# A change to a kernel

A Trainium2 kernel in raw Bass. Each change is traced through the code before it is run; then its result is given, and at the end why.

## The inputs

From the reference program:

~~~python
kernel_name = 'mk_cond_resid_d4_seqx_r8_0b0ad2'
~~~

The reference program's inputs, by name, type and shape:

~~~text
x: float32 [32, 32, 256]
itok_B_0_3: int32 [32]
itok_B_0_7: int32 [32]
itok_B_1_198: int32 [32]
itok_Bx257_0_4111: int32 [32, 257]
itok_B_37_3939: int32 [32]
L0_cond_W_base: float32 [256, 256]
L0_cond_Wt: float32 [256, 256]
L0_cond_A: float32 [4, 16, 256]
L0_cond_B_w: float32 [4, 256, 16]
L0_cond_Wp: float32 [256, 256]
L0_cond_scaling: float32 [4]
L1_cond_weights: float32 [8, 32, 32]
L2_cond_weights: float32 [200, 32, 32]
L3_cond_Wq: float32 [256, 256]
L3_cond_Wk: float32 [128, 256]
L3_cond_Wv: float32 [128, 256]
L3_cond_Wo: float32 [256, 256]
L3_cond_q_norm_scale: float32 [32]
L3_cond_k_norm_scale: float32 [32]
L3_cond_k_blocks: float32 [4112, 4, 16, 32]
L3_cond_v_blocks: float32 [4112, 4, 16, 32]
~~~

## The kernel

This version passes the check below. Parts that the changes do not touch are left out, as marked.

~~~python
from contextlib import ExitStack
import concourse.bass as bass
import numpy as np
from concourse import mybir
ALU = mybir.AluOpType
ACT = mybir.ActivationFunctionType
F32 = mybir.dt.float32
BF16 = mybir.dt.bfloat16
I32 = mybir.dt.int32
U32 = mybir.dt.uint32
U16 = mybir.dt.uint16
AX_X = mybir.AxisListType.X
B, T, D = 32, 32, 256
P = 128
BT = P // T
TILES = B // BT
TOK = B * T
C = D // P
E, R = 4, 16
ER = E * R
G, HH, HD = 4, 2, 32
HALF = HD // 2
KW = G * HD
QW = HH * KW
HEADS = G * HH + G
WINDOW = 128
BLOCK = 16
SLOTS = 257
LOOK = 12
BACK = WINDOW // BLOCK
RUNS = 3
NCOL = B + TILES
COLS_AT_ONCE = NCOL // 4
KEYS = WINDOW + T
STEP_W = HH * WINDOW + WINDOW
EPS = 1e-6
SCALE = float(D) ** -0.5
MASKED = -1e30
BIAS = float(1 << 17)
NONE = float(1 << 20)
MAGIC = 12582912.0
TWO_PI = (6.28125, 0.0019350051879882812, 3.019916050561552e-07)
PI_SAFE = 3.1415925
AHEAD = 5
FIRST, EACH = 16, 3
LATE = (2, 4, 5)
CONST = {}
# ... lines 48 to 54 left out
CONST_W = _at
INTS = {"lens_col": (0, NCOL), "lens_rb": (NCOL, 1), "w1_idx": (NCOL + 1, 1), "w2_idx": (NCOL + 2, 1),
        "adapter_idx": (NCOL + 3, B), "table": (NCOL + 3 + B, SLOTS)}
INTS_W = NCOL + 3 + B + SLOTS
LOW = {"Wt": (0, D), "AT": (C * D, ER), "Bo": (C * (D + ER), ER), "WpT": (C * (D + 2 * ER), D)}
LOW_W = C * (2 * D + 2 * ER)
# ... lines 61 to 63 left out
    def put(name, v):
        a, n = CONST[name]
        c[:, a:a + n] = v
# ... lines 67 to 83 left out
def mask_constants():
    t, key = np.arange(T)[:, None], np.arange(KEYS)[None]
    band = np.where((key > t) & (key <= t + WINDOW), 0.0, MASKED)
    sel = np.zeros((2, 32, B, G, T))
    sel[0] = np.eye(T)[:, None, None, :]
    sel[1] = np.eye(B)[:, :, None, None]
    return [(v.astype(np.float32).view(np.uint32) >> 16).astype(np.uint16) for v in (band, sel.reshape(64, B * P))]
def free(ap, *dims):
    return bass.AP(tensor=ap.tensor, offset=ap.offset, ap=[list(ap.ap[0])] + [list(d) for d in dims])
def dram(ap, *dims):
    return bass.AP(tensor=ap.tensor, offset=ap.offset, ap=[list(d) for d in dims])
def cond_resid_kernel(nc, ints, const, low, xT, WbT, W1T, W2, WqkvT, WoT, cache, band, select,
                      new_rows, w1_rows, w2_rows, out):
    with ExitStack() as ctx:
        def sb(name, shape, dt=F32):
            return ctx.enter_context(nc.sbuf_tensor(name, shape, dt))
        def sem(name):
            return ctx.enter_context(nc.semaphore(name))
        bank = [ctx.enter_context(nc.psum_tensor(f"bank{i}", [P, 512], F32)) for i in range(8)]
# ... lines 103 to 156 left out
        qkv = sb("qkv", [P, TILES, QW + 2 * KW])
# ... lines 158 to 161 left out
        normed = sb("normed", [P, 2 * QW])
        same = sb("same", [P, 2 * QW])
        cross = sb("cross", [P, 2 * QW])
        unread = sb("unread", [P, 1])
        hist = sb("hist", [P, B, 2 * KW])
        qbd = sb("qbd", [P, 2, HH * BT, G, T])
        Vbd = sb("Vbd", [P, 2, BT, KW])
        negmax = sb("negmax", [P, 4, HH])
        esum = sb("esum", [P, 2, BT * HH])
        rsum = sb("rsum", [P, BT * HH])
        rdiag = sb("rdiag", [P, 2, BT * HH, T])
        shared = sb("shared", [P, 8 * (HH * KEYS + STEP_W + T)])
        Pr = shared[:, 0:8 * HH * KEYS].rearrange("p (n h k) -> p n h k", n=8, h=HH)
        ring = shared[:, 8 * HH * KEYS:].rearrange("p (n k) -> p n k", n=8)
        above = shared[:, 0:NCOL * RUNS * B].rearrange("p (n j) -> p n j", n=NCOL)
        PTn = sb("PTn", [P, 2, 2 * HH * P])
        oT = sb("oT", [P, 2, HH, BT, T])
        res = sb("res", [P, 2, D])
        def cv(name, rows=slice(0, P)):
            a, n = CONST[name]
            return cst[rows, a:a + n]
        def iv(name, rows=slice(0, P)):
            a, n = INTS[name]
            return ints_sb[rows, a:a + n]
        def lv(name):
            a, n = LOW[name]
            return low_sb[:, a:a + C * n].rearrange("p (c n) -> p c n", c=C)
# ... lines 189 to 193 left out
        s_own = [sem(f"s_own{g}") for g in range(TILES)]
        s_patch = [sem(f"s_patch{b}") for b in range(B)]
        s_out = [sem(f"s_out{g}") for g in range(2)]
        z_bd, z_misc = sem("z_bd"), sem("z_misc")
        v_chain = sem("v_chain")
        g_chain, g_ang, g_rot, g_B2, g_run = map(sem, ("g_chain", "g_ang", "g_rot", "g_B2", "g_run"))
        v_look, v_ang, v_idx, v_run, v_patch, v_wb, v_zm, v_scale, v_M, v_dyn = map(sem, (
            "v_look", "v_ang", "v_idx", "v_run", "v_patch", "v_wb", "v_zm", "v_scale", "v_M", "v_dyn"))
        v_ksum, v_k, v_qsum, v_q, v_max, v_kn, v_qbd, v_vbd, v_rdiag, v_o, v_res = map(sem, (
            "v_ksum", "v_k", "v_qsum", "v_q", "v_max", "v_kn", "v_qbd", "v_vbd", "v_rdiag", "v_o", "v_res"))
        a_AW, a_C, a_x1, a_x3T, a_x3, a_kv, a_ksq, a_kroot, a_qraw, a_qsq, a_qroot, a_sin, a_near = map(sem, (
            "a_AW", "a_C", "a_x1", "a_x3T", "a_x3", "a_kv", "a_ksq", "a_kroot", "a_qraw", "a_qsq", "a_qroot", "a_sin", "a_near"))
        a_exp, a_qbd, a_step, a_ptn = map(sem, ("a_exp", "a_qbd", "a_step", "a_ptn"))
        p_look, p_AW, p_C, p_z, p_x1, p_M, p_x3T, p_x3, p_kv, p_qraw = map(sem, (
            "p_look", "p_AW", "p_C", "p_z", "p_x1", "p_M", "p_x3T", "p_x3", "p_kv", "p_qraw"))
        p_qT, p_kn, p_s, p_step, p_ptn, p_o, p_res = map(sem, ("p_qT", "p_kn", "p_s", "p_step", "p_ptn", "p_o", "p_res"))
        looked_ps = bank[0][:, 0:LOOK * NCOL].rearrange("p (j n) -> p j n", j=LOOK)
        AW_ps = bank[1][:, 0:C * ER].rearrange("p (c n) -> p c n", c=C)
        C_ps = bank[2][0:ER, 0:D]
        z_ps = [bank[3], bank[4]]
        x1_ps = [bank[5][:, 0:D], bank[6][:, 0:D], bank[7][:, 0:D]]
        M_ps = [bank[1][:, :].rearrange("p (i n) -> p i n", i=4), bank[2][:, :].rearrange("p (i n) -> p i n", i=4)]
        x3T_ps = [bank[3][:, 0:D].rearrange("p (c n) -> p c n", c=C), bank[4][:, 0:D].rearrange("p (c n) -> p c n", c=C)]
        x3_ps = [bank[3][:, 0:D], bank[4][:, 0:D]]
        kv_ps = [bank[i][:, 0:2 * KW] for i in (5, 6, 7)]
        q_ps = [bank[i][:, 0:QW] for i in (0, 1, 2)]
        S_ps = [bank[i][:, 0:HH * KEYS].rearrange("p (h k) -> p h k", h=HH) for i in (0, 1)]
        qT_ps = bank[2][:, 0:HH * P].rearrange("p (h k) -> p h k", h=HH)
        step_ps = [bank[3][:, 0:STEP_W], bank[4][:, 0:STEP_W]]
        PTn_ps = bank[5][:, 0:HH * P].rearrange("p (h k) -> p h k", h=HH)
        rsum_ps = bank[5][:, HH * P:2 * HH * P]
        O_ps = bank[6][:, 0:BT * HH * T].rearrange("p (b h t) -> p b h t", b=BT, h=HH)
        res_ps = bank[7][:, 0:D]
        kn_ps = bank[7][:, D:D + P]
        block = ctx.enter_context(nc.Block())
        @block.sync
        def _(sp):
            sp.dma_start(ints_sb[:], ints).then_inc(s_int, 16)
            sp.dma_start(low_sb[:], low).then_inc(s_low, 16)
            sp.dma_start(Wb_sb[:], WbT.rearrange("p (c n) -> p c n", c=C)).then_inc(s_wb, 16)
            for got, gathered, rows, wrote in ((s_w1g, w1_sb, w1_rows, s_w1d), (s_w2g, w2_sb, w2_rows, s_w2d)):
                sp.wait_ge(got, 16)
                sp.dma_start(rows, gathered[:]).then_inc(wrote, 16)
            sp.wait_ge(z_bd, 2)
            for rows, wrote, bd, done in ((w2_rows, s_w2d, bd2, s_bd2), (w1_rows, s_w1d, bd1, s_bd1)):
                sp.wait_ge(wrote, 16)
                for j in range(BT):
                    src = rows.rearrange("(n j) (k c) -> j k n c", j=BT, k=T)[j]
                    sp.dma_start(bd[T * j:T * j + T, :, T * j:T * j + T], src).then_inc(done, 16)
            sp.dma_start(Wo_sb[:], WoT.rearrange("p (h n) -> p h n", h=HH)).then_inc(s_wo, 16)
            new_tiles = new_rows.rearrange("(i p) n -> p i n", p=P)
            for j in range(TILES // 2):
                sp.wait_ge(v_k, j + 1)
                sp.wait_ge(a_kv, 2 * j + 2)
                sp.dma_start(new_tiles[:, 2 * j:2 * j + 2, :], qkv[:, 2 * j:2 * j + 2, QW:]).then_inc(s_new, 16)
            for i in range(TILES):
                sp.wait_ge(v_res, i + 1)
                sp.dma_start(out[P * i:P * i + P, :], res[:, i % 2, :]).then_inc(s_out[i % 2], 16)
            sp.wait_ge(s_out[0], 16 * (TILES // 2))
            sp.wait_ge(s_out[1], 16 * (TILES // 2))
        @block.gpsimd
        def _(pool):
            count = [0]
            def link(ins):
                count[0] += 1
                ins.then_inc(g_chain, 1)
                pool.wait_ge(g_chain, count[0])
            nc.gpsimd.memset(bd1[:], 0.0).then_inc(z_bd, 1)
            nc.gpsimd.memset(bd2[:], 0.0).then_inc(z_bd, 1)
            pool.wait_ge(s_int, 16)
            for rows, table, name, got in ((w1_sb, W1T, "w1_idx", s_w1g), (w2_sb, W2, "w2_idx", s_w2g)):
                nc.gpsimd.indirect_dma_start(
                    rows[:], None, table,
                    bass.IndirectOffsetOnAxis(ap=iv(name, slice(0, B)).bitcast(U32), axis=0)).then_inc(got, 16)
            pool.wait_ge(s_cst, 16)
            link(nc.gpsimd.tensor_scalar(pos[:], iv("lens_col")[:, B:NCOL], cv("t"), None, ALU.add))
# ... lines 270 to 273 left out
            nc.gpsimd.tensor_scalar(turns[:, :, 1, :], ang[:, :, 1, :], 1.0 / (2.0 * np.pi), None,
                                    ALU.mult).then_inc(g_ang, 1)
            def gather(i):
                for b in range(BT * i, BT * i + BT):
                    nc.gpsimd.indirect_dma_start(
                        hist[:, b, :], None, cache,
                        bass.IndirectOffsetOnAxis(ap=hist_idx[:, b:b + 1].bitcast(U32), axis=0)).then_inc(s_hist[i], 16)
            def within(part):
                pool.wait_ge(a_near, COLS_AT_ONCE * (part + 1))
                pool.wait_ge(v_run, 2)
                to_all = above[:, COLS_AT_ONCE * part:COLS_AT_ONCE * (part + 1), :]
                nc.gpsimd.tensor_tensor(to_all, free(run_reach[:], (0, COLS_AT_ONCE), (1, RUNS * B)), to_all,
                                        ALU.subtract).then_inc(g_run, 1)
            def patch(i):
                nc.gpsimd.indirect_dma_start(
                    qkv[:, i, QW:], None, new_rows,
                    bass.IndirectOffsetOnAxis(ap=patch_idx[:, B + i:B + i + 1].bitcast(U32), axis=0),
                    bounds_check=TOK - 1, oob_is_err=False).then_inc(s_own[i], 16)
                pool.wait_ge(s_hist[i], 16 * BT)
                for b in range(BT * i, BT * i + BT):
                    nc.gpsimd.indirect_dma_start(
                        hist[:, b, :], None, new_rows,
                        bass.IndirectOffsetOnAxis(ap=patch_idx[:, b:b + 1].bitcast(U32), axis=0),
                        bounds_check=TOK - 1, oob_is_err=False).then_inc(s_patch[b], 16)
            pool.wait_ge(g_ang, 2)
            nc.gpsimd.memset(sel_sb[64:P, :, :].bitcast(F32), 0.0).then_inc(z_misc, 1)
            pool.wait_ge(z_misc, 1)
            nc.gpsimd.memset(maskr[:].bitcast(F32), 0.0).then_inc(z_misc, 1)
            nc.gpsimd.memset(qbd[:], 0.0).then_inc(z_misc, 1)
            nc.gpsimd.memset(Vbd[:], 0.0).then_inc(z_misc, 1)
            pool.wait_ge(v_idx, 1)
            gather(0)
            within(0)
            pool.wait_ge(s_bd2, 16 * BT)
            nc.gpsimd.tensor_tensor(bd2[:], bd2[:], free(cv("ident"), (0, TILES), (1, P)), ALU.add).then_inc(g_B2, 1)
            within(1)
            pool.wait_ge(v_scale, 1)
            pool.wait_ge(a_sin, 1)
            for w in range(2):
                for table, scale, fn in ((rot_same, plus1, 0), (rot_cross, cross1, 1)):
                    nc.gpsimd.tensor_tensor(free(table[:, 0, w, :], (2 * HD, TILES), (HALF, 2), (1, HALF)),
                                            free(cossin[:, 0, fn, :], (2 * HALF, TILES), (0, 2), (1, HALF)),
                                            free(scale[:, w, :], (0, TILES), (HALF, 2), (1, HALF)), ALU.mult).then_inc(g_rot, 1)
            within(2)
            within(3)
# ... lines 319 to 328 left out
        def _(act):
# ... lines 330 to 332 left out
            act.wait_ge(p_AW, 1)
            nc.scalar.copy(AW_sb[:], AW_ps).then_inc(a_AW, 1)
            act.wait_ge(p_C, 1)
            nc.scalar.copy(C_sb[:], C_ps).then_inc(a_C, 1)
            act.wait_ge(v_ang, 1)
            nc.scalar.activation(cossin[:], ang[:], ACT.Sin).then_inc(a_sin, 1)
            act.wait_ge(v_run, 1)
            nc.scalar.activation(unread[:], eps[:], ACT.Sqrt)
            def distances(cols):
                for c in cols:
                    nc.scalar.activation(above[:, c, :], run_sum[:], ACT.Square, scale=-0.5,
                                         bias=row_of[:, c:c + 1]).then_inc(a_near, 1)
            distances(range(FIRST))
            for i in range(TILES):
                act.wait_ge(p_x1, i + 1)
                nc.scalar.copy(x1[:, i, :], x1_ps[i % 3]).then_inc(a_x1, 1)
                distances(range(FIRST + EACH * i, min(FIRST + EACH * (i + 1), NCOL)))
            def k_root(j):
                act.wait_ge(v_ksum, j + 1)
                nc.scalar.activation(root[:, 2 * j:2 * j + 2, HH * G:HEADS], ssum[:, 2 * j:2 * j + 2, HH * G:HEADS],
                                     ACT.Sqrt, scale=1.0 / HD, bias=eps[:, 0:1]).then_inc(a_kroot, 1)
            for i in range(TILES + 1):
                if i < TILES:
                    act.wait_ge(p_x3T, i + 1)
                    nc.scalar.copy(x3T[:, i, :, :], x3T_ps[i % 2]).then_inc(a_x3T, 1)
                if i >= 1:
                    j = i - 1
                    act.wait_ge(p_kv, i)
                    nc.scalar.copy(qkv[:, j, QW:], kv_ps[j % 3]).then_inc(a_kv, 1)
                    act.wait_ge(a_kv, i)
                    nc.scalar.activation(sq[:, j, 0:KW], qkv[:, j, QW:QW + KW], ACT.Square).then_inc(a_ksq, 1)
                    if j >= 2 and j % 2 == 0:
                        k_root(j // 2 - 1)
            act.wait_ge(z_misc, 4)
            act.dma_start(sel_sb[0:64, :, :].bitcast(U16), select.rearrange("p (b n) -> p b n", b=B)).then_inc(s_mask, 16)
            act.dma_start(maskr[0:T, :].bitcast(U16), band).then_inc(s_mask, 16)
            def q_root(j):
                act.wait_ge(v_qsum, j + 1)
                nc.scalar.activation(root[:, 2 * j:2 * j + 2, 0:HH * G], ssum[:, 2 * j:2 * j + 2, 0:HH * G],
                                     ACT.Sqrt, scale=1.0 / HD, bias=eps[:, 0:1]).then_inc(a_qroot, 1)
            for j in range(TILES):
                act.wait_ge(p_qraw, j + 1)
                nc.scalar.copy(qkv[:, j, 0:QW], q_ps[j % 3]).then_inc(a_qraw, 1)
                if j == 0:
                    k_root(TILES // 2 - 1)
                act.wait_ge(a_qraw, j + 1)
                nc.scalar.activation(sq[:, j, :], qkv[:, j, 0:QW], ACT.Square).then_inc(a_qsq, 1)
                act.wait_ge(p_x3, j + 1)
                nc.scalar.copy(x1[:, j, :], x3_ps[j % 2]).then_inc(a_x3, 1)
                if j == 3:
                    q_root(0)
            q_root(1)
            def step_out(m):
                act.wait_ge(p_step, m + 3)
                if m >= 6:
                    act.wait_ge(p_s, m - 5)
                if m >= 10:
                    act.wait_ge(p_o, m - 9)
                cols = slice(0 if m >= 2 else HH * WINDOW, STEP_W if m + 2 < B else HH * WINDOW)
                nc.scalar.copy(ring[:, (m + 2) % 8, cols], step_ps[m % 2][:, cols]).then_inc(a_step, 1)
            def exps(n):
                g, j = divmod(n, BT)
                act.wait_ge(v_max, n + 1)
                if n >= 8:
                    act.wait_ge(p_step, n - 3)
                    act.wait_ge(p_ptn, g - 1)
                    act.wait_ge(v_rdiag, g - 1)
                for h in range(HH):
                    nc.scalar.activation(Pr[:, n % 8, h, :], S_ps[n % 2][:, h, :], ACT.Exp, bias=negmax[:, n % 4, h:h + 1],
                                         accum_out=esum[:, g % 2, HH * j + h:HH * j + h + 1]).then_inc(a_exp, 1)
            def qbd_out(g):
                act.wait_ge(p_qT, g + 1)
                if g >= 2:
                    act.wait_ge(p_s, BT * (g - 1))
                if g == 0:
                    act.wait_ge(z_misc, 4)
                for j in range(G // 2, G):
                    rows = slice(HD * j, HD * j + HD)
                    last = nc.scalar.copy(qbd[rows, g % 2, :, j, :],
                                          bank[2][rows, 0:HH * P].rearrange("p (n t) -> p n t", t=T))
                last.then_inc(a_qbd, 1)
            def ptn_out(g):
                act.wait_ge(p_ptn, g + 1)
                if g >= 2:
                    act.wait_ge(p_o, BT * (g - 1))
                    act.wait_ge(v_o, g - 1)
                nc.scalar.copy(PTn[:, g % 2, :], bank[5][:, :]).then_inc(a_ptn, 1)
            qbd_out(0)
            q_root(2)
            q_root(3)
            step_out(-2)
            step_out(-1)
            nc.scalar.activation(unread[:], eps[:], ACT.Exp)
            for n in range(B + 7):
                g, k = divmod(n, BT)
                if n < B:
                    exps(n)
                if n < B + 2:
                    step_out(n)
                if k == 1 and 1 <= g <= TILES:
                    ptn_out(g - 1)
                if k == 2 and g + 1 < TILES:
                    qbd_out(g + 1)
        @block.vector
        def _(dve):
            count = [0]
            def link(ins):
                count[0] += 1
                ins.then_inc(v_chain, 1)
                dve.wait_ge(v_chain, count[0])
# ... lines 443 to 453 left out
            nc.vector.tensor_tensor(look_all[:], free(cv("ident"), (0, 3), (1, P)), free(looked[:], (1, 3), (0, P)),
                                    ALU.mult).then_inc(v_look, 1)
            nc.vector.tensor_tensor(look_own[:], free(cv("pick"), (0, 3), (1, 4 * TILES)),
                                    free(looked[:], (1, 3), (0, 4 * TILES)), ALU.mult).then_inc(v_look, 1)
            link(nc.vector.tensor_single_scalar(inblk[:], iv("lens_col"), BLOCK - 1, ALU.bitwise_and))
            link(nc.vector.tensor_tensor(place[:], inblk[:], cv("offset"), ALU.add))
# ... lines 460 to 473 left out
            nc.vector.tensor_copy(cross1[:, :, 0:HALF], plus1[:, :, 0:HALF])
            nc.vector.tensor_scalar(cross1[:, :, HALF:HD], plus1[:, :, HALF:HD], -1.0, None, ALU.mult).then_inc(v_scale, 1)
            dve.wait_ge(p_look, 1)
            link(nc.vector.tensor_tensor(hit[:], hit[:], looked_ps, ALU.mult))
# ... lines 478 to 493 left out
            nc.vector.scalar_tensor_tensor(out=run_reach[:], in0=run_len[:], scalar=0.25, in1=run_len[:],
                                           op0=ALU.mult, op1=ALU.mult).then_inc(v_run, 1)
            dve.wait_ge(s_wb, 16)
            for c in range(C):
                w = Wb_sb[:, c, P * c:P * c + P]
                nc.vector.tensor_tensor(w, w, cv("ident"), ALU.add).then_inc(v_wb, 1)
            link(nc.vector.tensor_scalar(mask0[:], iv("adapter_idx", slice(0, ER)), cv("adapter", slice(0, ER)),
                                         cv("scaling", slice(0, ER)), ALU.is_equal, ALU.mult))
# ... lines 502 to 506 left out
            def find(part):
                dve.wait_ge(g_run, part + 1)
                cols = slice(COLS_AT_ONCE * part, COLS_AT_ONCE * (part + 1))
                to_all = above[:, cols, :]
                link(nc.vector.scalar_tensor_tensor(
                    out=to_all, in0=to_all, scalar=0.0,
                    in1=free(run_shift[:], (0, COLS_AT_ONCE), (1, RUNS * B)), op0=ALU.is_gt, op1=ALU.mult))
                link(nc.vector.tensor_reduce(best[:, cols], to_all, AX_X, ALU.max))
# ... lines 515 to 520 left out
            def rotate(w, heads, j, steps=range(4)):
# ... lines 522 to 541 left out
                return last
            def square_sums(j, heads, first):
                two = slice(2 * j, 2 * j + 2)
                return nc.vector.tensor_reduce(ssum[:, two, first:first + heads],
                                               sq[:, two, 0:heads * HD].rearrange("p i (g d) -> p i g d", d=HD),
                                               AX_X, ALU.add)
            def k_sums(j):
                dve.wait_ge(a_ksq, 2 * j + 2)
                square_sums(j, G, HH * G).then_inc(v_ksum, 1)
            find(3)
            link(nc.vector.tensor_single_scalar(nobody[:], best[:], 0.0, ALU.is_equal))
# ... lines 553 to 556 left out
            for j in range(TILES // 2):
                k_sums(j)
                dve.wait_ge(a_kroot, j + 1)
                rotate(1, G, j).then_inc(v_k, 1)
            dve.wait_ge(z_misc, 2)
            link(nc.vector.tensor_scalar(lens_dyn[32:64, :], iv("lens_rb", slice(32, 64)), -1.0, float(WINDOW), ALU.mult, ALU.add))
            nc.vector.tensor_scalar(maskr[32:64, 0:WINDOW], cv("key", slice(32, 64)), lens_dyn[32:64, 0:1], MASKED,
                                    ALU.is_lt, ALU.mult).then_inc(v_dyn, 1)
            def q_sums(j):
                dve.wait_ge(a_qsq, 2 * j + 2)
                square_sums(j, HH * G, 0).then_inc(v_qsum, 1)
            q_sums(0)
            q_sums(1)
            dve.wait_ge(a_qroot, 1)
            rotate(0, HH * G, 0).then_inc(v_q, 1)
            def qbd_out(g):
                dve.wait_ge(p_qT, g + 1)
                if g >= 2:
                    dve.wait_ge(p_s, BT * (g - 1))
                if g == 0:
                    dve.wait_ge(z_misc, 4)
                for j in range(G // 2):
                    rows = slice(HD * j, HD * j + HD)
                    last = nc.vector.tensor_copy(qbd[rows, g % 2, :, j, :],
                                                 bank[2][rows, 0:HH * P].rearrange("p (n t) -> p n t", t=T))
                last.then_inc(v_qbd, 1)
            def new_keys_out(g):
                dve.wait_ge(p_kn, g + 1)
                if g >= 2:
                    dve.wait_ge(p_s, BT * (g - 1))
                first = BT * g % 8
                nc.vector.tensor_copy(ring[:, first:first + BT, STEP_W:],
                                      kn_ps.rearrange("p (b t) -> p b t", b=BT)).then_inc(v_kn, 1)
            def max_of(n):
                dve.wait_ge(p_s, n + 1)
                if n >= 4:
                    dve.wait_ge(a_exp, HH * (n - 3))
                nc.vector.tensor_reduce(negmax[:, n % 4, :], S_ps[n % 2], AX_X, ALU.max, negate=True).then_inc(v_max, 1)
            def sums_of(g):
                dve.wait_ge(a_exp, HH * BT * (g + 1))
                if g >= 2:
                    dve.wait_ge(p_ptn, g - 1)
                link(nc.vector.reciprocal(rsum[:], esum[:, g % 2, :]))
                nc.vector.tensor_tensor(rdiag[:, g % 2, :, :], free(cv("t_eye"), (0, BT * HH), (1, T)),
                                        free(rsum[:], (1, BT * HH), (0, T)), ALU.mult).then_inc(v_rdiag, 1)
            def values_apart(g):
                dve.wait_ge(s_own[g], 16)
                if g >= 2:
                    dve.wait_ge(p_o, BT * (g - 1))
                for j in range(BT):
                    rows = slice(T * j, T * j + T)
                    last = nc.vector.tensor_copy(Vbd[rows, g % 2, j, :], qkv[rows, g, QW + KW:])
                last.then_inc(v_vbd, 1)
            def o_out(g):
                dve.wait_ge(p_o, BT * (g + 1))
                if g >= 2:
                    dve.wait_ge(p_res, g - 1)
                nc.vector.tensor_tensor(oT[:, g % 2, :, :, :].rearrange("p h b t -> p b h t"), O_ps,
                                        PTn[:, g % 2, HH * P:].rearrange("p (b h t) -> p b h t", b=BT, h=HH),
                                        ALU.mult).then_inc(v_o, 1)
            def res_out(g):
                dve.wait_ge(p_res, g + 1)
                if g >= 2:
                    dve.wait_ge(s_out[g % 2], 16 * (g // 2))
                elif g == 0:
                    dve.wait_ge(a_x3, TILES)
                nc.vector.tensor_tensor(res[:, g % 2, :], res_ps, x1[:, g, :], ALU.add).then_inc(v_res, 1)
            qbd_out(0)
            q_sums(2)
            q_sums(3)
            new_keys_out(0)
            for n in range(B + 8):
                g, k = divmod(n, BT)
                if n < B:
                    max_of(n)
                if k == 0 and 1 <= g <= TILES:
                    sums_of(g - 1)
                    values_apart(g - 1)
                if k == 1 and n >= 9:
                    o_out((n - 9) // BT)
                if k == 2 and g + 1 < TILES:
                    new_keys_out(g + 1)
                    qbd_out(g + 1)
                if k == 3 and n >= 10:
                    res_out((n - 11) // BT)
                j, at = n // 8 + 1, n % 8
                if j < TILES // 2 and at < 4:
                    if at == 0:
                        dve.wait_ge(a_qroot, j + 1)
                    last = rotate(0, HH * G, j, (at,))
                    if at == 3:
                        last.then_inc(v_q, 1)
        @block.tensor
        def _(pe):
# ... lines 651 to 660 left out
            nc.tensor.matmul(looked_ps[:, :, B:NCOL], cv("same"), look_own[:].rearrange("p m (r n) -> p (m r) n", n=TILES),
                             start=True, stop=True).then_inc(p_look, 1)
            for j in range(C):
                last = nc.tensor.matmul(C_ps, Bo_v[:, j, :], Wp_v[:, j, :], start=(j == 0), stop=(j == C - 1))
# ... lines 665 to 674 left out
            for i in range(TILES):
# ... lines 676 to 680 left out
                pe.wait_ge(v_zm, i // 4 + 1)
                nc.tensor.matmul(x1_ps[i % 3], zm[:, rows], C_sb[:], start=False, stop=True).then_inc(p_x1, 1)
                if i in (4, 5):
                    if i == 4:
# ... lines 685 to 690 left out
            def mix(i):
                pe.wait_ge(v_M, i // 4 + 1)
                pe.wait_ge(a_x1, i + 1)
                if i >= 2:
                    pe.wait_ge(a_x3T, i - 1)
                elif i == 0:
                    pe.wait_ge(v_zm, 2)
                for c in range(C):
                    last = nc.tensor.matmul(x3T_ps[i % 2][:, c, :], x1[:, i, P * c:P * c + P], M_sb[:, i, :],
                                            start=True, stop=True)
                last.then_inc(p_x3T, 1)
# ... lines 702 to 715 left out
            for i in range(TILES):
# ... lines 717 to 726 left out
                elif i == 0:
                    pe.wait_ge(a_x3T, TILES)
                nc.tensor.matmul(x3_ps[i % 2], M_sb[:, i, :], x1[:, i, :], start=True, stop=True).then_inc(p_x3, 1)
            def queries_in(g):
                pe.wait_ge(v_q, g // 2 + 1)
                if g >= 1:
                    pe.wait_ge(a_qbd, g)
                    pe.wait_ge(v_qbd, g)
                else:
                    pe.wait_ge(a_qraw, TILES)
                for h in range(HH):
                    last = nc.tensor.transpose(qT_ps[:, h, :], qkv[:, g, KW * h:KW * h + KW], cv("ident"))
                last.then_inc(p_qT, 1)
            def new_keys_in(g):
                pe.wait_ge(s_own[g], 16)
                if g >= 1:
                    pe.wait_ge(v_kn, g)
                    if g >= 4:
                        pe.wait_ge(v_res, g - 3)
                else:
                    pe.wait_ge(a_kv, TILES)
                nc.tensor.transpose(kn_ps, qkv[:, g, QW:QW + KW], cv("ident")).then_inc(p_kn, 1)
            def step_in(m):
                if m >= 0:
                    pe.wait_ge(a_step, m + 1)
                elif m == -2:
                    pe.wait_ge(a_x3, TILES)
                ps = step_ps[m % 2]
                if m + 2 < B:
                    pe.wait_ge(s_patch[m + 2], 16)
                    last = nc.tensor.transpose(ps[:, HH * WINDOW:], hist[:, m + 2, 0:KW], cv("ident"))
                if m >= 2:
                    pe.wait_ge(a_exp, HH * (m - 1))
                    for h in range(HH):
                        last = nc.tensor.transpose(ps[:, WINDOW * h:WINDOW * h + WINDOW], Pr[:, (m - 2) % 8, h, 0:WINDOW],
                                                   cv("ident"))
                last.then_inc(p_step, 1)
            def scores(n):
                g, j = divmod(n, BT)
                pe.wait_ge(a_step, n + 1)
                if j == 0:
                    pe.wait_ge(v_kn, g + 1)
                    pe.wait_ge(v_qbd, g + 1)
                    pe.wait_ge(a_qbd, g + 1)
                if n == 0:
                    pe.wait_ge(s_mask, 32)
                    pe.wait_ge(v_dyn, 1)
                if n >= 2:
                    pe.wait_ge(a_exp, HH * (n - 1))
                nc.tensor.matmul(S_ps[n % 2], sel_sb[:, n, :], free(maskr[:], (0, HH), (1, KEYS)), start=True, stop=False)
                for h in range(HH):
                    last = nc.tensor.matmul(S_ps[n % 2][:, h, :], qbd[:, g % 2, BT * h + j, :, :].rearrange("p g t -> p (g t)"),
                                            ring[:, n % 8, HH * WINDOW:], start=False, stop=(h == HH - 1))
                last.then_inc(p_s, 1)
            def probs_new_in(g):
                if g >= 1:
                    pe.wait_ge(a_ptn, g)
                else:
                    pe.wait_ge(a_kv, TILES)
                for h in range(HH):
                    for j in range(BT):
                        nc.tensor.matmul(PTn_ps[T * j:T * j + T, h, :], Pr[:, (BT * g + j) % 8, h, WINDOW:KEYS], cv("ident"),
                                         start=True, stop=True)
                pe.wait_ge(v_rdiag, g + 1)
                nc.tensor.matmul(rsum_ps, cv("group"), rdiag[:, g % 2, :, :].rearrange("p n t -> p (n t)"),
                                 start=True, stop=True).then_inc(p_ptn, 1)
            def values(n):
                g, j = divmod(n, BT)
                pe.wait_ge(a_step, n + 5)
                if j == 0:
                    pe.wait_ge(a_ptn, g + 1)
                    pe.wait_ge(v_vbd, g + 1)
                    if g >= 1:
                        pe.wait_ge(v_o, g)
                for part in range(2):
                    for k in range(G):
                        rows = slice(HD * k, HD * k + HD)
                        cols = slice(T * k, T * k + T)
                        if part == 0:
                            nc.tensor.matmul(O_ps[rows, j], hist[:, n, KW + HD * k:KW + HD * k + HD],
                                             free(ring[:, (n + 4) % 8, cols], (WINDOW, HH), (1, T)),
                                             start=True, stop=False)
                        else:
                            last = nc.tensor.matmul(O_ps[rows, j], Vbd[:, g % 2, j, rows], PTn_v[:, g % 2, :, cols],
                                                    start=False, stop=True)
                last.then_inc(p_o, 1)
            def rows_out(g):
                if g >= 1:
                    pe.wait_ge(v_res, g)
                pe.wait_ge(v_kn, min(g + 4, TILES))
                pe.wait_ge(v_o, g + 1)
                for h in range(HH):
                    last = nc.tensor.matmul(res_ps, oT[:, g % 2, h, :, :].rearrange("p b t -> p (b t)"), Wo_sb[:, h, :],
                                            start=(h == 0), stop=(h == HH - 1))
                last.then_inc(p_res, 1)
            PTn_v = PTn[:, :, 0:HH * P].rearrange("p i (h k) -> p i h k", h=HH)
            queries_in(0)
            new_keys_in(0)
            step_in(-2)
            step_in(-1)
            pe.wait_ge(s_wo, 16)
            for n in range(B + 7):
                g, k = divmod(n, BT)
                if n < B:
                    scores(n)
                if k == 2 and g + 1 < TILES:
                    new_keys_in(g + 1)
                if n < B + 2:
                    step_in(n)
                if k == 1 and g + 1 < TILES:
                    queries_in(g + 1)
                if k == 1 and 1 <= g <= TILES:
                    probs_new_in(g - 1)
                if 6 <= n < B + 6:
                    values(n - 6)
                if k == 2 and n >= 10:
                    rows_out((n - 10) // BT)
def kernel(**inputs):
    import concourse.bacc as bacc
    from concourse.bass_utils import run_bass_kernel_spmd
    a = {k: np.asarray(v) for k, v in inputs.items()}
    lens = a["itok_B_37_3939"]
    def heads_last(w):
        return w.reshape(G, HH, HD, D).transpose(3, 1, 0, 2).reshape(D, QW)
    def by_position(blocks):
        return blocks.transpose(0, 2, 1, 3).reshape(-1, KW)
    def over_partitions(w):
        return w.reshape(C, P, -1).transpose(1, 0, 2).reshape(P, -1)
    def every(v):
        return np.tile(v[None], (P, 1))
    band, select = mask_constants()
    per_batch = [np.tile(v.reshape(B, -1), (P // B, 1)) for v in (
        lens, a["itok_B_0_7"], a["itok_B_1_198"], a["itok_Bx257_0_4111"])]
    arrays = {
        "ints": np.concatenate([every(lens), np.repeat(lens.reshape(TILES, BT).T, T, 0), *per_batch[:3],
                                every(a["itok_B_0_3"]), per_batch[3]], axis=1),
        "const": np.concatenate([constants()[:, :CONST["q_scale"][0]], every(a["L3_cond_q_norm_scale"]),
                                 every(a["L3_cond_k_norm_scale"]),
                                 np.tile(np.repeat(a["L0_cond_scaling"], R), P // ER)[:, None]], axis=1),
        "low": np.concatenate([over_partitions(w) for w in (
            a["L0_cond_Wt"], a["L0_cond_A"].reshape(ER, D).T,
            a["L0_cond_B_w"].transpose(1, 0, 2).reshape(D, ER), a["L0_cond_Wp"].T)], axis=1),
        "xT": over_partitions(a["x"].reshape(TOK, D).T),
        "WbT": over_partitions(a["L0_cond_W_base"].T),
        "W1T": a["L1_cond_weights"].transpose(0, 2, 1).reshape(-1, T * T),
        "W2": a["L2_cond_weights"].reshape(-1, T * T),
        "WqkvT": over_partitions(np.concatenate(
            [heads_last(a["L3_cond_Wq"]), a["L3_cond_Wk"].T, a["L3_cond_Wv"].T], axis=1)),
        "WoT": over_partitions(a["L3_cond_Wo"].reshape(D, G, HH, HD).transpose(2, 1, 3, 0).reshape(D, D)),
        "cache": np.concatenate([by_position(a["L3_cond_k_blocks"]), by_position(a["L3_cond_v_blocks"])], axis=1),
        "band": band,
        "select": select,
    }
    arrays = {k: np.ascontiguousarray(v) for k, v in arrays.items()}
    nc = bacc.Bacc("TRN2", target_bir_lowering=False, num_devices=1)
    args = [nc.dram_tensor(k, v.shape, mybir.dt.from_np(v.dtype), kind="ExternalInput").ap() for k, v in arrays.items()]
    for name, shape in (("new_rows", [TOK, 2 * KW]), ("w1_rows", [B, T * T]), ("w2_rows", [B, T * T])):
        args.append(nc.dram_tensor(name, shape, F32, kind="Internal").ap())
    args.append(nc.dram_tensor("out", [TOK, D], F32, kind="ExternalOutput").ap())
    cond_resid_kernel(nc, *args)
    got = run_bass_kernel_spmd(nc, [arrays], core_ids=[0])
    return got.results[0]["out"].reshape(B, T, D)
~~~

## The check

Each version is built for the chip and then run in the instruction-level simulator with its race detector on. The run must end, and the outputs must be finite and agree with the reference within bounds. A version can fail by a data race, a semaphore race, a deadlock, NaN or inf, wrong values, a read of memory that it has not written, or a refusal by the build. The simulator fills memory that was never written with NaN and refuses most reads of bytes that still belong to an earlier tile. The race detector takes semaphore waits and drains, with what follows from them, as order. Queue order serves between TensorE's matmuls and transposes, except in the row-tile case below; on another engine it does not order a compute instruction's write after an earlier compute instruction's read, whatever the distance. It also counts as data races, when nothing orders them, two engines on one PSUM bank and 32-partition quadrant, reads included; two matmuls from different row tiles of one tiling mode into one bank and quadrant; and two Pool instructions in which different Q7 cores both read or both write the same 16 partitions, the cores being counted from each operand's start partition. A wait on an engine's compute instruction covers its earlier compute instructions. Most reads of SBUF or PSUM bytes last written under another tensor's name are refused, padding included.

## Change 1, to the kernel above

~~~diff
--- before.py
+++ after.py
@@ -165,7 +165,6 @@
         unread = sb("unread", [P, 1])
         hist = sb("hist", [P, B, 2 * KW])
         qbd = sb("qbd", [P, 2, HH * BT, G, T])
-        Vbd = sb("Vbd", [P, 2, BT, KW])
         negmax = sb("negmax", [P, 4, HH])
         esum = sb("esum", [P, 2, BT * HH])
         rsum = sb("rsum", [P, BT * HH])
@@ -174,7 +173,9 @@
         Pr = shared[:, 0:8 * HH * KEYS].rearrange("p (n h k) -> p n h k", n=8, h=HH)
         ring = shared[:, 8 * HH * KEYS:].rearrange("p (n k) -> p n k", n=8)
         above = shared[:, 0:NCOL * RUNS * B].rearrange("p (n j) -> p n j", n=NCOL)
-        PTn = sb("PTn", [P, 2, 2 * HH * P])
+        Pr_new = sb("Pr_new", [P, 2, HH, BT, T])
+        PTbd = sb("PTbd", [P, 2, G, BT, HH, T])
+        rsum_wide = sb("rsum_wide", [P, BT * HH * T])
         oT = sb("oT", [P, 2, HH, BT, T])
         res = sb("res", [P, 2, D])
         def cv(name, rows=slice(0, P)):
@@ -199,14 +200,14 @@
         g_chain, g_ang, g_rot, g_B2, g_run = map(sem, ("g_chain", "g_ang", "g_rot", "g_B2", "g_run"))
         v_look, v_ang, v_idx, v_run, v_patch, v_wb, v_zm, v_scale, v_M, v_dyn = map(sem, (
             "v_look", "v_ang", "v_idx", "v_run", "v_patch", "v_wb", "v_zm", "v_scale", "v_M", "v_dyn"))
-        v_ksum, v_k, v_qsum, v_q, v_max, v_kn, v_qbd, v_vbd, v_rdiag, v_o, v_res = map(sem, (
-            "v_ksum", "v_k", "v_qsum", "v_q", "v_max", "v_kn", "v_qbd", "v_vbd", "v_rdiag", "v_o", "v_res"))
+        v_ksum, v_k, v_qsum, v_q, v_max, v_kn, v_qbd, v_new, v_ptn, v_rdiag, v_rsum, v_o, v_res = map(sem, (
+            "v_ksum", "v_k", "v_qsum", "v_q", "v_max", "v_kn", "v_qbd", "v_new", "v_ptn", "v_rdiag", "v_rsum", "v_o", "v_res"))
         a_AW, a_C, a_x1, a_x3T, a_x3, a_kv, a_ksq, a_kroot, a_qraw, a_qsq, a_qroot, a_sin, a_near = map(sem, (
             "a_AW", "a_C", "a_x1", "a_x3T", "a_x3", "a_kv", "a_ksq", "a_kroot", "a_qraw", "a_qsq", "a_qroot", "a_sin", "a_near"))
         a_exp, a_qbd, a_step, a_ptn = map(sem, ("a_exp", "a_qbd", "a_step", "a_ptn"))
         p_look, p_AW, p_C, p_z, p_x1, p_M, p_x3T, p_x3, p_kv, p_qraw = map(sem, (
             "p_look", "p_AW", "p_C", "p_z", "p_x1", "p_M", "p_x3T", "p_x3", "p_kv", "p_qraw"))
-        p_qT, p_kn, p_s, p_step, p_ptn, p_o, p_res = map(sem, ("p_qT", "p_kn", "p_s", "p_step", "p_ptn", "p_o", "p_res"))
+        p_qT, p_kn, p_s, p_step, p_ptn, p_rsum, p_o, p_res = map(sem, ("p_qT", "p_kn", "p_s", "p_step", "p_ptn", "p_rsum", "p_o", "p_res"))
         looked_ps = bank[0][:, 0:LOOK * NCOL].rearrange("p (j n) -> p j n", j=LOOK)
         AW_ps = bank[1][:, 0:C * ER].rearrange("p (c n) -> p c n", c=C)
         C_ps = bank[2][0:ER, 0:D]
@@ -221,10 +222,13 @@
         qT_ps = bank[2][:, 0:HH * P].rearrange("p (h k) -> p h k", h=HH)
         step_ps = [bank[3][:, 0:STEP_W], bank[4][:, 0:STEP_W]]
         PTn_ps = bank[5][:, 0:HH * P].rearrange("p (h k) -> p h k", h=HH)
-        rsum_ps = bank[5][:, HH * P:2 * HH * P]
+        def PTn_by_head(rows):
+            return PTn_ps[rows].rearrange("p h (g t) -> p g h t", g=G)
         O_ps = bank[6][:, 0:BT * HH * T].rearrange("p (b h t) -> p b h t", b=BT, h=HH)
+        rsum_ps = bank[5][:, HH * P:]
         res_ps = bank[7][:, 0:D]
         kn_ps = bank[7][:, D:D + P]
+        KV, KVN, KS, KN, KF, KA = 0, 8, 1, 2, 1, 3
         block = ctx.enter_context(nc.Block())
         @block.sync
         def _(sp):
@@ -300,7 +304,7 @@
             pool.wait_ge(z_misc, 1)
             nc.gpsimd.memset(maskr[:].bitcast(F32), 0.0).then_inc(z_misc, 1)
             nc.gpsimd.memset(qbd[:], 0.0).then_inc(z_misc, 1)
-            nc.gpsimd.memset(Vbd[:], 0.0).then_inc(z_misc, 1)
+            nc.gpsimd.memset(PTbd[:], 0.0).then_inc(z_misc, 1)
             pool.wait_ge(v_idx, 1)
             gather(0)
             within(0)
@@ -395,7 +399,7 @@
                 act.wait_ge(v_max, n + 1)
                 if n >= 8:
                     act.wait_ge(p_step, n - 3)
-                    act.wait_ge(p_ptn, g - 1)
+                    act.wait_ge(v_new, g - 1)
                     act.wait_ge(v_rdiag, g - 1)
                 for h in range(HH):
                     nc.scalar.activation(Pr[:, n % 8, h, :], S_ps[n % 2][:, h, :], ACT.Exp, bias=negmax[:, n % 4, h:h + 1],
@@ -411,12 +415,14 @@
                     last = nc.scalar.copy(qbd[rows, g % 2, :, j, :],
                                           bank[2][rows, 0:HH * P].rearrange("p (n t) -> p n t", t=T))
                 last.then_inc(a_qbd, 1)
-            def ptn_out(g):
+            def new_probs_out(g):
                 act.wait_ge(p_ptn, g + 1)
                 if g >= 2:
                     act.wait_ge(p_o, BT * (g - 1))
-                    act.wait_ge(v_o, g - 1)
-                nc.scalar.copy(PTn[:, g % 2, :], bank[5][:, :]).then_inc(a_ptn, 1)
+                for j in range(BT // 2, BT):
+                    rows = slice(T * j, T * j + T)
+                    last = nc.scalar.copy(PTbd[rows, g % 2, :, j, :, :], PTn_by_head(rows))
+                last.then_inc(a_ptn, 1)
             qbd_out(0)
             q_root(2)
             q_root(3)
@@ -427,10 +433,10 @@
                 g, k = divmod(n, BT)
                 if n < B:
                     exps(n)
+                if k == KA and 1 <= g <= TILES:
+                    new_probs_out(g - 1)
                 if n < B + 2:
                     step_out(n)
-                if k == 1 and 1 <= g <= TILES:
-                    ptn_out(g - 1)
                 if k == 2 and g + 1 < TILES:
                     qbd_out(g + 1)
         @block.vector
@@ -595,25 +601,36 @@
             def sums_of(g):
                 dve.wait_ge(a_exp, HH * BT * (g + 1))
                 if g >= 2:
-                    dve.wait_ge(p_ptn, g - 1)
+                    dve.wait_ge(p_rsum, g - 1)
                 link(nc.vector.reciprocal(rsum[:], esum[:, g % 2, :]))
                 nc.vector.tensor_tensor(rdiag[:, g % 2, :, :], free(cv("t_eye"), (0, BT * HH), (1, T)),
                                         free(rsum[:], (1, BT * HH), (0, T)), ALU.mult).then_inc(v_rdiag, 1)
-            def values_apart(g):
-                dve.wait_ge(s_own[g], 16)
+            def new_probs_in(g):
+                if g >= 2:
+                    dve.wait_ge(p_ptn, g - 1)
+                first = BT * g % 8
+                nc.vector.tensor_copy(Pr_new[:, g % 2, :, :, :],
+                                      Pr[:, first:first + BT, :, WINDOW:].rearrange("p n h k -> p h n k")).then_inc(v_new, 1)
+            def new_probs_out(g):
+                dve.wait_ge(p_ptn, g + 1)
                 if g >= 2:
                     dve.wait_ge(p_o, BT * (g - 1))
-                for j in range(BT):
+                elif g == 0:
+                    dve.wait_ge(z_misc, 4)
+                for j in range(BT // 2):
                     rows = slice(T * j, T * j + T)
-                    last = nc.vector.tensor_copy(Vbd[rows, g % 2, j, :], qkv[rows, g, QW + KW:])
-                last.then_inc(v_vbd, 1)
+                    last = nc.vector.tensor_copy(PTbd[rows, g % 2, :, j, :, :], PTn_by_head(rows))
+                last.then_inc(v_ptn, 1)
+            def sums_out(g):
+                dve.wait_ge(p_rsum, g + 1)
+                nc.vector.tensor_copy(rsum_wide[:], rsum_ps).then_inc(v_rsum, 1)
             def o_out(g):
                 dve.wait_ge(p_o, BT * (g + 1))
+                dve.wait_ge(v_rsum, g + 1)
                 if g >= 2:
                     dve.wait_ge(p_res, g - 1)
                 nc.vector.tensor_tensor(oT[:, g % 2, :, :, :].rearrange("p h b t -> p b h t"), O_ps,
-                                        PTn[:, g % 2, HH * P:].rearrange("p (b h t) -> p b h t", b=BT, h=HH),
-                                        ALU.mult).then_inc(v_o, 1)
+                                        rsum_wide[:].rearrange("p (b h t) -> p b h t", b=BT, h=HH), ALU.mult).then_inc(v_o, 1)
             def res_out(g):
                 dve.wait_ge(p_res, g + 1)
                 if g >= 2:
@@ -631,14 +648,18 @@
                     max_of(n)
                 if k == 0 and 1 <= g <= TILES:
                     sums_of(g - 1)
-                    values_apart(g - 1)
+                    new_probs_in(g - 1)
                 if k == 1 and n >= 9:
                     o_out((n - 9) // BT)
+                if k == KA and 1 <= g <= TILES:
+                    new_probs_out(g - 1)
                 if k == 2 and g + 1 < TILES:
                     new_keys_out(g + 1)
                     qbd_out(g + 1)
                 if k == 3 and n >= 10:
                     res_out((n - 11) // BT)
+                if k == KS + 1 and 1 <= g <= TILES:
+                    sums_out(g - 1)
                 j, at = n // 8 + 1, n % 8
                 if j < TILES // 2 and at < 4:
                     if at == 0:
@@ -778,37 +799,43 @@
                     last = nc.tensor.matmul(S_ps[n % 2][:, h, :], qbd[:, g % 2, BT * h + j, :, :].rearrange("p g t -> p (g t)"),
                                             ring[:, n % 8, HH * WINDOW:], start=False, stop=(h == HH - 1))
                 last.then_inc(p_s, 1)
-            def probs_new_in(g):
+            def new_probs_in(g):
                 if g >= 1:
                     pe.wait_ge(a_ptn, g)
+                    pe.wait_ge(v_ptn, g)
+                    pe.wait_ge(v_rsum, g)
                 else:
                     pe.wait_ge(a_kv, TILES)
+                pe.wait_ge(v_new, g + 1)
                 for h in range(HH):
-                    for j in range(BT):
-                        nc.tensor.matmul(PTn_ps[T * j:T * j + T, h, :], Pr[:, (BT * g + j) % 8, h, WINDOW:KEYS], cv("ident"),
-                                         start=True, stop=True)
+                    last = nc.tensor.transpose(PTn_ps[:, h, :], Pr_new[:, g % 2, h, :, :].rearrange("p n k -> p (n k)"),
+                                               cv("ident"))
+                last.then_inc(p_ptn, 1)
+            def new_values(g):
+                pe.wait_ge(a_ptn, g + 1)
+                pe.wait_ge(v_ptn, g + 1)
+                for k in range(G):
+                    last = nc.tensor.matmul(bank[6][HD * k:HD * k + HD, 0:BT * HH * T],
+                                     qkv[:, g, QW + KW + HD * k:QW + KW + HD * k + HD],
+                                     PTbd[:, g % 2, k, :, :, :].rearrange("p b h t -> p (b h t)"), start=False, stop=True)
+                return last
+            def sums_in(g):
                 pe.wait_ge(v_rdiag, g + 1)
                 nc.tensor.matmul(rsum_ps, cv("group"), rdiag[:, g % 2, :, :].rearrange("p n t -> p (n t)"),
-                                 start=True, stop=True).then_inc(p_ptn, 1)
+                                 start=True, stop=True).then_inc(p_rsum, 1)
             def values(n):
                 g, j = divmod(n, BT)
                 pe.wait_ge(a_step, n + 5)
-                if j == 0:
-                    pe.wait_ge(a_ptn, g + 1)
-                    pe.wait_ge(v_vbd, g + 1)
-                    if g >= 1:
-                        pe.wait_ge(v_o, g)
-                for part in range(2):
-                    for k in range(G):
-                        rows = slice(HD * k, HD * k + HD)
-                        cols = slice(T * k, T * k + T)
-                        if part == 0:
-                            nc.tensor.matmul(O_ps[rows, j], hist[:, n, KW + HD * k:KW + HD * k + HD],
-                                             free(ring[:, (n + 4) % 8, cols], (WINDOW, HH), (1, T)),
-                                             start=True, stop=False)
-                        else:
-                            last = nc.tensor.matmul(O_ps[rows, j], Vbd[:, g % 2, j, rows], PTn_v[:, g % 2, :, cols],
-                                                    start=False, stop=True)
+                if j == 0 and g >= 1:
+                    pe.wait_ge(v_o, g)
+                for k in range(G):
+                    rows = slice(HD * k, HD * k + HD)
+                    cols = slice(T * k, T * k + T)
+                    last = nc.tensor.matmul(O_ps[rows, j], hist[:, n, KW + HD * k:KW + HD * k + HD],
+                                            free(ring[:, (n + 4) % 8, cols], (WINDOW, HH), (1, T)),
+                                            start=(j == 0), stop=False)
+                if j == BT - 1:
+                    last = new_values(g)
                 last.then_inc(p_o, 1)
             def rows_out(g):
                 if g >= 1:
@@ -819,7 +846,6 @@
                     last = nc.tensor.matmul(res_ps, oT[:, g % 2, h, :, :].rearrange("p b t -> p (b t)"), Wo_sb[:, h, :],
                                             start=(h == 0), stop=(h == HH - 1))
                 last.then_inc(p_res, 1)
-            PTn_v = PTn[:, :, 0:HH * P].rearrange("p i (h k) -> p i h k", h=HH)
             queries_in(0)
             new_keys_in(0)
             step_in(-2)
@@ -831,14 +857,18 @@
                     scores(n)
                 if k == 2 and g + 1 < TILES:
                     new_keys_in(g + 1)
+                if k == KN and 1 <= g <= TILES and KF == 0:
+                    new_probs_in(g - 1)
                 if n < B + 2:
                     step_in(n)
+                if k == KN and 1 <= g <= TILES and KF == 1:
+                    new_probs_in(g - 1)
                 if k == 1 and g + 1 < TILES:
                     queries_in(g + 1)
-                if k == 1 and 1 <= g <= TILES:
-                    probs_new_in(g - 1)
                 if 6 <= n < B + 6:
                     values(n - 6)
+                if k == KS and n >= 6:
+                    sums_in((n-KS) // BT - 1)
                 if k == 2 and n >= 10:
                     rows_out((n - 10) // BT)
 def kernel(**inputs):
~~~

### Trace

1. The diff, in order.
- SBUF: `Vbd` and `PTn` go; `Pr_new` [128,2,2,4,32], `PTbd` [128,2,4,4,2,32] and `rsum_wide` [128,256] come.
- Semaphores: `v_vbd` goes; `v_new`, `v_ptn`, `v_rsum`, `p_rsum` come.
- PSUM views: `PTn_by_head`; `rsum_ps` stays in bank 5, columns 256 to 511. Constants are `KS=1, KN=2, KF=1, KA=3`; `KV` and `KVN` are set only.
- Pool: the `Vbd` memset becomes `PTbd`.
- ACT: `exps` waits on `v_new` in place of `p_ptn`; `ptn_out` becomes `new_probs_out` at k==3.
- DVE: `sums_of` waits on `p_rsum`; `values_apart` becomes `new_probs_in`; `new_probs_out` at k==3 and `sums_out` at k==2 are added; `o_out` reads `rsum_wide`.
- PE: `probs_new_in` splits into `new_probs_in` (k==2) and `sums_in` (k==1); `values` uses one start per tile and calls `new_values` at j==3.

2. Space and names. Removed: `Vbd` 2·4·128·4 = 4096 bytes and `PTn` 1024·4 = 4096 bytes. Added: `PTbd` 2048·4 = 8192, `Pr_new` 512·4 = 2048, `rsum_wide` 1024. Growth is 3072 bytes per partition; the total cannot be formed because allocations are left out. The unpacked lists match in length: 13 DVE names to 13, 8 PE names to 8.

3. New operands. `Pr_new[:, g % 2, h, :, :]` flattens to [128,128], legal for a transpose into `PTn_ps[:, h, :]`. `PTn_by_head(rows)` gives [32, G, HH, T], matching `PTbd[rows, g % 2, :, j, :, :]`. `new_values` has K=128, M=32, N=256, inside bank 6. ACT and DVE are allowed to read PSUM. The shapes hold.

4. Does `start=(j == 0)` lose sums? In quadrant k the j=0 matmul clears the bank's bits and sets those of columns 0 to 63. The matmuls for j=1 to 3 find clear bits in their own columns and overwrite. `new_values` then finds all 256 bits set and adds. The Trainium skill's PSUM page describes exactly this per quadrant and column, so the accumulation is right.

5. Is `PTbd` written before it is read? Pool clears it before the fourth `z_misc` increment. DVE waits `z_misc` 4 at g==0, and ACT has waited for 4 before its mask DMAs. The diagonal blocks are then copied by DVE (j=0,1) and ACT (j=2,3), in different quadrants of bank 5. `new_values` waits on both counters.

6. `values(0)` loses its waits on `a_ptn` and `v_vbd`. Bank 6 last held `x1_ps` and `kv_ps`, read by ACT copies. `pe.wait_ge(a_step, 5)` stands on an ACT instruction issued after those copies, and a wait covers earlier ones on that engine. For the `qkv` value rows, `new_keys_in(g)` has already waited `s_own[g]` on PE. Neither removed wait leaves a hole here.

7. Who increments `p_rsum`, and when? Only `sums_in`, called by `if k == KS and n >= 6: sums_in((n-KS) // BT - 1)`. With KS=1, k==1 holds at n = 1, 5, 9, ..., 33, 37. The test `n >= 6` drops n=5, the trip on which the argument would be (5-1)//4-1 = 0. First call: n=9, argument 8//4-1 = 1. Middle: n=21, argument 4. Last: n=37, since the loop ends at 38, argument 8. So `sums_in(0)` is never issued, and the first possible increment of `p_rsum` is at PE trip 9.

8. Who needs `p_rsum` first? DVE has `if k == KS + 1 and 1 <= g <= TILES: sums_out(g - 1)`. At n=6, g=1 and k=2, so `sums_out(0)` runs `dve.wait_ge(p_rsum, 1)`. It follows `max_of(6)`, `new_keys_out(2)` and `qbd_out(2)` in that trip; `max_of(7)` comes only in trip 7.

9. Can PE reach trip 9's `sums_in` while DVE stands there? DVE has issued max_of 0 to 6, so `v_max` can reach 7. ACT's `exps(7)` waits `act.wait_ge(v_max, 8)`, so `a_exp` stops at 2·7 = 14. PE at n=8: `scores(8)` needs `a_exp` ≥ 2·7 = 14, which is met. PE at n=9 begins with `scores(9)`, which needs `a_exp` ≥ 2·8 = 16. That is never met, and `sums_in(1)` comes after it in the same trip. The cycle is closed: DVE waits for PE trip 9, PE waits for ACT `exps(7)`, ACT waits for DVE trip 7. If any engine blocks earlier, the result is still a stop.

10. Might another line feed one of these? `p_rsum` is a new name, so left-out unchanged code cannot increment it. `v_max` and `a_exp` have their single producers in the printed loops. Nothing breaks the cycle.

11. A second stop sits at the end: n=37 calls `sums_in(8)`, which waits `v_rdiag` ≥ 9, while `sums_of` runs for g=1 to 8 and gives 8. Even without the first cycle PE would halt there.

12. Does a race come before the stop? The new accesses reached are few.
- DVE `new_probs_in(0)` reads `Pr` slots 0 to 3 after `sums_of(0)` has waited `a_exp` 8, so those writes are ordered.
- PE `new_probs_in(0)` at n=6 reads `Pr_new` after `v_new` 1 and writes bank 5, whose earlier ACT reads are covered by `a_kv`.
- ACT's and DVE's `new_probs_out(0)` lie in trip 7 and are not reached by either engine: ACT is held in `exps(7)`, DVE in trip 6.
- `exps(8)`, the first reuse of a `Pr` slot, is not reached.
- `values(0)` to `values(2)`, at n=6 to 8, write bank 6, and no reader is active there.

No unordered pair appears among them.

13. Weighing. The missing `sums_in(0)` stops three engines on every schedule, before any new overlap that could race; the surplus `sums_in(8)` is a second, later stop. The forecast is a deadlock, met first at DVE's `p_rsum` wait in trip 6.

Verdict before the run: it deadlocks (chance of passing: 2 in 100).

### Result

The version deadlocked.

~~~text
DeadlockException: Deadlock detected!
simulate(): machine quiescent with 12 timeline(s) still parked — deadlock:
  Core 0: PE waits for ACT, ACT waits for DVE, DVE waits for PE.
  Core 0: PE is stuck at I-1737 (EventSemaphore, just before kernel.py:797): a_step (Sem211) is 9 and must be >= 10. ACT I-616 (TensorCopy, kernel.py:396) would add 1, but comes 5 instructions after I-609, where ACT is stuck; 26 more instructions would add to it.
  Core 0: ACT is stuck at I-609 (Activation, kernel.py:405): v_max (Sem187) is 7 and must be >= 8. DVE I-1139 (TensorReduce, kernel.py:600) would add 1, but comes 2 instructions after I-1136, where DVE is stuck; 24 more instructions would add to it.
  Core 0: DVE is stuck at I-1136 (TensorCopy, kernel.py:626): p_rsum (Sem228) is 0 and must be >= 1. PE I-1764 (Matmult, kernel.py:824) would add 1, but comes 20 instructions after I-1737, where PE is stuck; 7 more instructions would add to it.
  Core 0: PL is stuck at I-2363 (EventSemaphore, just after kernel.py:2
~~~

## Trying a fix

Steps 7 to 9 found it: DVE's p_rsum 0 of 1, ACT's v_max 7 of 8, PE's a_step 9 of 10, before step 9's a_exp wait. A repair supplies sums_in(0) to sums_in(7), and orders sums_out(g) before new_probs_in(g), and o_out(g-1) before sums_out(g).

~~~diff
--- before.py
+++ after.py
@@ -624,4 +624,6 @@
             def sums_out(g):
                 dve.wait_ge(p_rsum, g + 1)
+                if g >= 1:
+                    dve.wait_ge(v_o, g)
                 nc.vector.tensor_copy(rsum_wide[:], rsum_ps).then_inc(v_rsum, 1)
             def o_out(g):
@@ -804,7 +806,7 @@
                     pe.wait_ge(a_ptn, g)
                     pe.wait_ge(v_ptn, g)
-                    pe.wait_ge(v_rsum, g)
                 else:
                     pe.wait_ge(a_kv, TILES)
+                pe.wait_ge(v_rsum, g + 1)
                 pe.wait_ge(v_new, g + 1)
                 for h in range(HH):
@@ -868,6 +870,6 @@
                 if 6 <= n < B + 6:
                     values(n - 6)
-                if k == KS and n >= 6:
-                    sums_in((n-KS) // BT - 1)
+                if k == KS and 1 <= g <= TILES:
+                    sums_in(g - 1)
                 if k == 2 and n >= 10:
                     rows_out((n - 10) // BT)
~~~

The calls now run at n = 5 to 33, eight in all. At least two hidden races close too: transposes into bank 5 while DVE reads rsum_ps, and rsum_wide rewritten after o_out's read. The new PE wait needs DVE trip 4g+6, whose own waits need only earlier PE and ACT work; the new DVE wait looks back one trip. Left-out lines and an overlooked overlap remain the risk. Chance of passing: 87 in 100.

The patched version passed the check.

The run confirms that the deadlock is gone; it was not a chip run. The patch cures the fault: `sums_in` serves tiles 0 to 7. The two added waits were not tested alone. One gives up overlap of `new_probs_in(g)` with `sums_out(g)` in bank 5. The race on `rsum_wide`, which the `v_o` wait closes, could instead be mended by two copies of `rsum_wide`, taken by `g % 2`, at 1024 bytes more.

## Why change 1 failed

The deciding rule is in the code: each engine runs its stream in order, and each awaited increment lies behind another engine's wait. Before the change, `probs_new_in` made both the transposed probabilities and the sums, and `ptn_out` read both, each under `k == 1 and 1 <= g <= TILES`, so producer and consumer served the same tiles. A chip would hang too, because the semaphore waits themselves form the cycle; not run there.

By the code, at least two races lay behind the stop. Two engines may not use one PSUM bank and quadrant unordered, yet `new_probs_in(g)` waited only for `v_rsum` g while `sums_out(g)` read bank 5. DVE queue order does not order a write after an earlier read, yet no printed wait put `sums_out(g)` after `o_out(g-1)`, which reads the single `rsum_wide`. Formerly one `p_ptn` increment closed both writes of bank 5, and `PTn` had two copies.

The trace in hindsight. The forecast of a deadlock was right. Step 7 decided it by listing the trips on which `sums_in` is issued; steps 8 and 9 closed the cycle. The `a_exp` wait that step 9 names in `scores(9)` is indeed unmet, but the message stops PE at the earlier wait of the same function.

The second stop in step 11 was not reached; in the patched version the guard `1 <= g <= TILES` ends the calls at `sums_in(7)`. Step 12 weighs only the accesses reached before the stop, so it did not have to meet the later overlaps, on bank 5 and on `rsum_wide`. The pass of the patched version agrees with steps 3 to 6, which the first result left untested beyond the stop.

To carry over. When a producer call and its consumer call are moved to loop trips with separate guards, list the trips and arguments of both for the first and last tile, and check that each awaited increment is issued before its engine must wait on the consumer. Then check the overlaps that the stop had hidden.
